# A change to a kernel

A Trainium2 kernel in Tile for eight cores. Each change is traced through the code before it is run; then its result is given, and at the end why.

## The inputs

From the reference program:

~~~python
kernel_name = 'mk_seq_preln_d1_jaxref_r4_95ad8f'
~~~

The reference program's inputs, by name, type and shape, before any split over the cores:

~~~text
L0_attn_hidden_states: bfloat16 [1, 2048, 512]
L0_attn_Wq: bfloat16 [512, 512]
L0_attn_Wk: bfloat16 [512, 512]
L0_attn_Wv: bfloat16 [512, 512]
L0_attn_Wb: bfloat16 [512, 8]
L0_attn_conv_q: bfloat16 [512, 4]
L0_attn_conv_k: bfloat16 [512, 4]
L0_attn_conv_v: bfloat16 [512, 4]
L0_attn_norm_w: bfloat16 [64]
L0_attn_Wo: bfloat16 [512, 512]
L0_ffn_gate_w: bfloat16 [16, 512]
L0_ffn_expert_up_w: bfloat16 [16, 704, 512]
L0_ffn_expert_down_w: bfloat16 [16, 512, 352]
L0_ffn_shared_up_w: bfloat16 [1408, 512]
L0_ffn_shared_down_w: bfloat16 [512, 704]
~~~

## The kernel

This version passes the check below.

~~~python
from concourse import mybir
import concourse.bass as bass
AF = mybir.ActivationFunctionType
OP = mybir.AluOpType
AX = mybir.AxisListType
BF = mybir.dt.bfloat16
F32 = mybir.dt.float32
I32 = mybir.dt.int32
G8 = [list(range(8))]
ALL = ("core_a", "core_b", "hbm")
CAP = 96
ROUNDS = (256 + CAP - 1) // CAP
def input_shard_spec():
    return {
        "L0_attn_hidden_states": (None, ALL, None),
        "L0_attn_conv_q": (ALL, None),
        "L0_attn_conv_k": (ALL, None),
        "L0_attn_conv_v": (ALL, None),
        "L0_ffn_expert_up_w": (ALL, None, None),
        "L0_ffn_expert_down_w": (ALL, None, None),
        "L0_ffn_shared_down_w": (None, ALL),
    }
def kernel(tc, ins, outs):
    nc = tc.nc
    x_d = ins["L0_attn_hidden_states"]
    out_d = outs[0]
    pid = nc.sync.partition_id()
    nosync = mybir.DependencyInfo(mybir.DependencyClass.NoSync, mybir.DependencyReason.DATA)
    cp = tc.sbuf_pool(name="const", bufs=1)
    with cp as cp, tc.sbuf_pool(name="keep", bufs=1) as kp, tc.psum_pool(name="psum", bufs=8) as pp:
        def ps(shape, dt=F32):
            return pp.tile(shape, dt, name="ps", tag="ps")
        flip = [0]
        def evac(out, in_):
            flip[0] ^= 1
            if flip[0]:
                return nc.scalar.copy(out, in_)
            return nc.vector.tensor_copy(out, in_)
        def after(inst, *earlier):
            for e in earlier:
                tc.add_manual_dep(inst.ins, e.ins.name, nosync, reason="issue order")
            return inst
        def warm(n, rhs):
            pd = ps([128, 512])
            for _ in range(n):
                nc.tensor.matmul(pd[:], onesb[:], rhs, start=True, stop=True)
        def exchange(pairs, stream, **kw):
            outs_ = [o for o, _, _ in pairs]
            with tc.collective(replica_groups=G8, shared_outs=outs_, sems=len(pairs), stream=stream) as cc:
                for sem, (o, i, pat) in zip(cc.sems, pairs):
                    kind = "rearrange" if "S" in pat.split("->")[0] else "repeat"
                    n = cc.remote_dma_broadcast_einops(o, i, remote_sem=sem, **{kind: pat})
                    cc.wait_inc(sem, n, acquire=[o])
        onesb = cp.tile([128, 128], BF, name="onesb")
        nc.gpsimd.memset(onesb[:], 1.0)
        ident = cp.tile([128, 128], BF, name="ident")
        nc.gpsimd.affine_select(
            out=ident[:], in_=onesb[:], compare_op=OP.is_equal, fill=0.0, base=0, pattern=[[-1, 128]], channel_multiplier=1
        )
        zer = cp.tile([128, 512], BF, name="zer")
        nc.vector.memset(zer[:], 0.0)
        nc.scalar.preload_act_table_set("natural_log_exp_and_others")
        eps5 = cp.tile([128, 1], F32, name="eps5")
        nc.gpsimd.memset(eps5[:], 1e-5)
        epso = cp.tile([128, 1], F32, name="epso")
        nc.gpsimd.memset(epso[:], 0.04096e-6)
        mlow = cp.tile([128, 128], BF, name="mlow")
        nc.gpsimd.memset(mlow[:], -1.0)
        nc.gpsimd.affine_select(
            out=mlow[:], in_=mlow[:], compare_op=OP.is_gt, fill=0.0, base=0, pattern=[[-1, 128]], channel_multiplier=1
        )
        mup = cp.tile([128, 128], BF, name="mup")
        nc.gpsimd.affine_select(
            out=mup[:], in_=onesb[:], compare_op=OP.is_ge, fill=0.0, base=0, pattern=[[1, 128]], channel_multiplier=-1
        )
        mupx = cp.tile([128, 128], BF, name="mupx")
        nc.gpsimd.affine_select(
            out=mupx[:], in_=onesb[:], compare_op=OP.is_gt, fill=0.0, base=0, pattern=[[1, 128]], channel_multiplier=-1
        )
        mlow64 = cp.tile([128, 64], BF, name="mlow64")
        id64 = cp.tile([128, 64], BF, name="id64")
        for lo in (0, 64):
            sl = slice(lo, lo + 64)
            nc.gpsimd.tensor_copy(mlow64[sl, :], mlow[sl, sl])
            nc.gpsimd.tensor_copy(id64[sl, :], ident[sl, sl])
        bones = cp.tile([128, 128], BF, name="bones")
        nc.gpsimd.memset(bones[:], 0.0)
        nc.gpsimd.memset(bones[0:64, 0:64], 1.0)
        nc.gpsimd.memset(bones[64:128, 64:128], 1.0)
        iota = cp.tile([128, CAP], F32, name="iota")
        nc.gpsimd.iota(iota[:], pattern=[[1, CAP]], base=1, channel_multiplier=0, allow_small_or_imprecise_dtypes=True)
        iotab = cp.tile([128, CAP], BF, name="iotab")
        nc.gpsimd.tensor_copy(iotab[:], iota[:])
        def newton_rsqrt(pool, y, v, shape):
            ti = pool.tile(shape, I32, name="nwt_i")
            t = pool.tile(shape, F32, name="nwt_t")
            nc.vector.tensor_scalar(ti[:], v.bitcast(I32), 1, None, OP.arith_shift_right)
            nc.vector.tensor_scalar(y.bitcast(I32), ti[:], -1, 0x5F3759DF, OP.mult, OP.add)
            for _ in range(3):
                nc.vector.scalar_tensor_tensor(t[:], y, -0.5, y, OP.mult, OP.mult)
                nc.vector.tensor_tensor(t[:], t[:], v, OP.mult)
                nc.vector.scalar_tensor_tensor(y, t[:], 1.5, y, OP.add, OP.mult)
        def exp_rsqrt(pool, y, v, shape, add, nm):
            t = pool.tile(shape, F32, name="lnt" + nm)
            nc.scalar.activation(t[:], v, AF.Ln, bias=add)
            return nc.scalar.activation(y, t[:], AF.Exp, scale=-0.5)
        def layernorm(pool, dst, src, nm):
            st = pool.tile([128, 2, 6], F32, name="st" + nm)
            mv = pool.tile([128, 2, 2], F32, name="mv" + nm)
            rs = pool.tile([128, 2, 2], F32, name="rs" + nm)
            for t in range(2):
                nc.vector.bn_stats(st[:, t, :], src[:, t, :])
                nc.vector.bn_aggr(mv[:, t, :], st[:, t, :])
            exp_rsqrt(pool, rs[:, :, 0], mv[:, :, 1], [128, 2], eps5[:], nm)
            nc.vector.scalar_tensor_tensor(rs[:, :, 1], mv[:, :, 0], -1.0, rs[:, :, 0], OP.mult, OP.mult)
            for t in range(2):
                nc.vector.tensor_scalar(dst[:, t, :], src[:, t, :], rs[:, t, 0:1], rs[:, t, 1:2], OP.mult, OP.add)
        def transpose_x(dst, src):
            for k2 in range(2):
                pt = ps([128, 2, 256], BF)
                for k in range(2):
                    for t in range(2):
                        kc = k2 * 2 + k
                        nc.tensor.transpose(
                            pt[:, k, t * 128 : t * 128 + 128], src[:, t, kc * 128 : kc * 128 + 128], ident[:]
                        )
                evac(dst[:, k2 * 2 : k2 * 2 + 2, :], pt[:])
        x_s = kp.tile([128, 2, 512], BF, name="x_s")
        wo = kp.tile([128, 8, 512], BF, name="wo")
        upT = kp.tile([128, 4, 2, 704], BF, name="upT")
        dnT = kp.tile([128, 2, 3, 512], BF, name="dnT")
        suT = kp.tile([128, 4, 2, 88], BF, name="suT")
        sdT = kp.tile([88, 512], BF, name="sdT")
        gT = kp.tile([128, 4, 16], BF, name="gT")
        suA = kp.tile([128, 8, 4, 2, 88], BF, name="suA")
        sdA = kp.tile([88, 8, 512], BF, name="sdA")
        kv = kp.tile([128, 8, 256], BF, name="kv")
        q = kp.tile([64, 8, 256], BF, name="q")
        beta = kp.tile([128, 8, 2], F32, name="beta")
        nwf = kp.tile([128, 1], F32, name="nwf")
        dkv = kp.tile([128, 4, 128], BF, name="dkv")
        dq = kp.tile([64, 4, 64], BF, name="dq")
        o_s = kp.tile([128, 8, 128], BF, name="o_s")
        o_r = kp.tile([128, 8, 128], BF, name="o_r")
        rows = [(0, 128), (128, 128), (256, 96), (352, 128), (480, 128), (608, 96)]
        with tc.sbuf_pool(name="raw", bufs=1) as rp:
            nc.sync.dma_start(out=x_s[:], in_=x_d[0].rearrange("(t p) d -> p t d", p=128))
            wk = rp.tile([128, 4, 512], BF, name="wk")
            wv = rp.tile([128, 4, 512], BF, name="wv")
            wq = rp.tile([128, 4, 512], BF, name="wq")
            wb = rp.tile([128, 4, 8], BF, name="wb")
            nc.scalar.dma_start(out=wk[:], in_=ins["L0_attn_Wk"][:, :].rearrange("(k p) c -> p k c", p=128))
            nc.sync.dma_start(out=wv[:], in_=ins["L0_attn_Wv"][:, :].rearrange("(k p) c -> p k c", p=128))
            nc.scalar.dma_start(out=wq[:], in_=ins["L0_attn_Wq"][:, :].rearrange("(k p) c -> p k c", p=128))
            nc.sync.dma_start(out=wb[:], in_=ins["L0_attn_Wb"][:, :].rearrange("(k p) c -> p k c", p=128))
            cvb = rp.tile([128, 2, 4], BF, name="cvb")
            nc.sync.dma_start(out=cvb[0:64, 0, :], in_=ins["L0_attn_conv_k"][:, :])
            nc.sync.dma_start(out=cvb[64:128, 0, :], in_=ins["L0_attn_conv_v"][:, :])
            nc.sync.dma_start(out=cvb[0:64, 1, :], in_=ins["L0_attn_conv_q"][:, :])
            gw = rp.tile([16, 512], BF, name="gw")
            nc.sync.dma_start(out=gw[:], in_=ins["L0_ffn_gate_w"][:, :])
            su_r = rp.tile([88, 2, 512], BF, name="su_r")
            sd_r = rp.tile([128, 4, 88], BF, name="sd_r")
            for i in range(2):
                nc.sync.dma_start(out=su_r[:, i, :], in_=ins["L0_ffn_shared_up_w"][bass.ds(pid * 88 + i * 704, 88), :])
            nc.sync.dma_start(out=sd_r[:], in_=ins["L0_ffn_shared_down_w"][:, :].rearrange("(c p) i -> p c i", p=128))
            up_r = rp.tile([128, 2, 6, 512], BF, name="up_r")
            dn_r = rp.tile([128, 2, 4, 352], BF, name="dn_r")
            for e in range(2):
                upw = ins["L0_ffn_expert_up_w"][e]
                for i, gu in ((0, 0), (3, 352)):
                    nc.sync.dma_start(
                        out=up_r[:, e, i : i + 2, :], in_=upw[gu : gu + 256, :].rearrange("(c p) d -> p c d", p=128)
                    )
                    nc.sync.dma_start(out=up_r[0:96, e, i + 2, :], in_=upw[gu + 256 : gu + 352, :])
                nc.sync.dma_start(
                    out=dn_r[:, e, :, :], in_=ins["L0_ffn_expert_down_w"][e].rearrange("(c p) i -> p c i", p=128)
                )
            nwb = rp.tile([128, 1], BF, name="nwb")
            for b in range(2):
                nc.sync.dma_start(
                    out=nwb[b * 64 : b * 64 + 64, :], in_=ins["L0_attn_norm_w"][:].rearrange("(p o) -> p o", o=1)
                )
            warm(16, zer[:])
            xn = rp.tile([128, 2, 512], BF, name="xn")
            layernorm(rp, xn, x_s, "a")
            xnT = rp.tile([128, 4, 256], BF, name="xnT")
            transpose_x(xnT, xn)
            wkv = rp.tile([128, 4, 8, 2, 64], BF, name="wkv")
            nc.vector.tensor_copy(wkv[:, :, :, 0, :], wk[:].rearrange("p k (h d) -> p k h d", d=64))
            nc.vector.tensor_copy(wkv[:, :, :, 1, :], wv[:].rearrange("p k (h d) -> p k h d", d=64))
            kv_s = rp.tile([128, 8, 256], BF, name="kv_s")
            q_s = rp.tile([64, 8, 256], BF, name="q_s")
            b_s = rp.tile([128, 8, 2], F32, name="b_s")
            pb = ps([128, 2, 8])
            for t in range(2):
                for kc in range(4):
                    nc.tensor.matmul(
                        pb[:, t, :], xnT[:, kc, t * 128 : t * 128 + 128], wb[:, kc, :], start=kc == 0, stop=kc == 3
                    )
            bt = rp.tile([128, 8, 2], F32, name="bt")
            i_bt = nc.scalar.activation(bt[:], pb[:].rearrange("p t h -> p h t"), AF.Exp, scale=-1.0)
            after(nc.scalar.preload_act_table_set("silu_and_others"), i_bt)
            nc.vector.tensor_scalar(bt[:], bt[:], 1.0, None, OP.add)
            nc.vector.reciprocal(b_s[:], bt[:])
            for h2 in range(4):
                p1 = ps([128, 2, 256])
                for i in range(2):
                    h = h2 * 2 + i
                    for kc in range(4):
                        nc.tensor.matmul(
                            p1[:, i, :],
                            wkv[:, kc, h, :, :].rearrange("p i d -> p (i d)"),
                            xnT[:, kc, :],
                            start=kc == 0,
                            stop=kc == 3,
                        )
                evac(kv_s[:, h2 * 2 : h2 * 2 + 2, :], p1[:])
            for h2 in range(4):
                p1 = ps([64, 2, 256])
                for i in range(2):
                    h = h2 * 2 + i
                    for kc in range(4):
                        i_pq = nc.tensor.matmul(
                            p1[:, i, :], wq[:, kc, h * 64 : h * 64 + 64], xnT[:, kc, :], start=kc == 0, stop=kc == 3
                        )
                evac(q_s[:, h2 * 2 : h2 * 2 + 2, :], p1[:])
            pat = "R p S f -> S p R f"
            exchange([(kv[:], kv_s[:], pat), (q[:], q_s[:], pat), (beta[:], b_s[:], pat)], "attn")
            cvf = rp.tile([128, 2, 4], F32, name="cvf")
            nc.vector.tensor_copy(cvf[:, 0, :], cvb[:, 0, :])
            nc.vector.tensor_copy(cvf[0:64, 1, :], cvb[0:64, 1, :])
            for i in range(4):
                nc.vector.tensor_scalar(dkv[:, i, :], ident[:], cvf[:, 0, i : i + 1], None, OP.mult)
                nc.vector.tensor_scalar(dq[:, i, :], ident[0:64, 0:64], cvf[0:64, 1, i : i + 1], None, OP.mult)
            for i in range(2):
                pt = ps([128, 4, 88], BF)
                for kc in range(4):
                    after(nc.tensor.transpose(pt[:, kc, :], su_r[:, i, kc * 128 : kc * 128 + 128], ident[0:88, 0:88]), i_pq)
                evac(suT[:, :, i, :], pt[:])
            pt = ps([88, 512], BF)
            for j in range(4):
                after(nc.tensor.transpose(pt[:, j * 128 : j * 128 + 128], sd_r[:, j, :], ident[:]), i_pq)
            evac(sdT[:], pt[:])
            exchange(
                [
                    (
                        suA[:].rearrange("p r k g i -> p r (k g i)"),
                        suT[:].rearrange("p k g i -> p (k g i)"),
                        "R p f -> S p R f",
                    ),
                    (sdA[:], sdT[:], "R p f -> S p R f"),
                ],
                "shared",
            )
            pt = ps([128, 4, 16], BF)
            for kc in range(4):
                after(nc.tensor.transpose(pt[:, kc, :], gw[:, kc * 128 : kc * 128 + 128], ident[0:16, 0:16]), i_pq)
            evac(gT[:], pt[:])
            for e in range(2):
                for i, (r0, rn) in enumerate(rows):
                    pt = ps([128, 4, 128], BF)
                    for kc in range(4):
                        after(nc.tensor.transpose(
                            pt[:, kc, 0:rn], up_r[0:rn, e, i, kc * 128 : kc * 128 + 128], ident[0:rn, 0:rn]
                        ), i_pq)
                    evac(upT[:, :, e, r0 : r0 + rn], pt[:, :, 0:rn])
                for c in range(3):
                    rn = rows[c][1]
                    pt = ps([128, 512], BF)
                    for j in range(4):
                        after(nc.tensor.transpose(
                            pt[0:rn, j * 128 : j * 128 + 128], dn_r[:, e, j, c * 128 : c * 128 + rn], ident[:]
                        ), i_pq)
                    evac(dnT[0:rn, e, c, :], pt[0:rn, :])
            nc.vector.tensor_scalar(nwf[:], nwb[:], 8.0, None, OP.mult)
        kvf = kv[:].rearrange("p r f -> p (r f)")
        qf = q[:].rearrange("p r f -> p (r f)")
        bet = beta[:].rearrange("p r t -> p (r t)")
        with tc.sbuf_pool(name="delta", bufs=1, reuse_waits="tile") as dp:
            for b in range(2):
                nc.sync.dma_start(
                    out=wo[b * 64 : b * 64 + 64, :, :], in_=ins["L0_attn_Wo"][:, :].rearrange("(h v) c -> v h c", v=64)
                )
            Sall = dp.tile([64, 17, 64], BF, name="Sall")
            T = [dict() for _ in range(4)]
            def tl(g, nm, shape, dt=BF, bufs=1):
                T[g][nm] = t = dp.tile(shape, dt, name=f"{nm}{g}", bufs=bufs)
                return t
            def st_conv(g):
                t0 = g * 512
                kvc = tl(g, "kvc", [128, 512])
                qc = tl(g, "qc", [64, 512])
                for src, dg, dst, M in ((kvf, dkv, kvc, 128), (qf, dq, qc, 64)):
                    pc = ps([M, 512])
                    for i in (3, 2, 1, 0):
                        s = 3 - i
                        lo = s if g == 0 else 0
                        nc.tensor.matmul(
                            pc[:, lo:512], dg[:, i, :], src[:, t0 + lo - s : t0 + 512 - s], start=i == 3, stop=i == 0
                        )
                    T[g]["silu"] = nc.scalar.activation(dst[:], pc[:], AF.Silu)
            shr = {}
            def st_ksq(g):
                kvc = T[g]["kvc"]
                ksq = tl(g, "ksq", [64, 512])
                nc.vector.tensor_tensor(ksq[:], kvc[0:64, :], kvc[0:64, :], OP.mult)
                if g == 0:
                    shr["pss"] = ps([128, 16])
                for j in range(4):
                    n = g * 4 + j
                    nc.tensor.matmul(
                        shr["pss"][:, n : n + 1], ksq[:, j * 128 : j * 128 + 128], onesb[0:64, 0:1], start=True, stop=True
                    )
            sc = dp.tile([128, 4, 16], F32, name="sc")
            def st_scal(g):
                if g:
                    return
                nc.vector.tensor_scalar(sc[:, 0, :], shr["pss"][:], 1e-6, None, OP.add)
                newton_rsqrt(dp, sc[:, 1, :], sc[:, 0, :], [128, 16])
                nc.vector.tensor_tensor(sc[:, 2, :], sc[:, 1, :], bet, OP.mult)
                nc.vector.tensor_tensor(sc[:, 3, :], sc[:, 2, :], sc[:, 1, :], OP.mult)
            def dg(g, lo=0, hi=128):
                return sc[lo:hi, 3, g * 4 : g * 4 + 4].unsqueeze(2).broadcast_to([hi - lo, 4, 64])
            def st_g(g):
                kvc = T[g]["kvc"]
                pg = T[g]["pg"] = ps([128, 2, 4, 64])
                for j in range(4):
                    h0, h1 = (slice(j * 128 + h * 64, j * 128 + h * 64 + 64) for h in range(2))
                    nc.tensor.matmul(pg[0:64, 0, j, :], kvc[0:64, h0], kvc[0:64, h0], start=True, stop=True)
                    nc.tensor.matmul(pg[64:128, 0, j, :], kvc[0:64, h1], kvc[0:64, h1], start=True, stop=True)
                    nc.tensor.matmul(pg[64:128, 1, j, :], kvc[0:64, h1], kvc[0:64, h0], start=True, stop=True)
            def st_mt(g):
                kvc, qc = T[g]["kvc"], T[g]["qc"]
                pm = ps([128, 4, 128])
                for j in range(4):
                    sl = slice(j * 128, j * 128 + 128)
                    nc.tensor.matmul(pm[:, j, :], kvc[0:64, sl], qc[:, sl], start=True, stop=True)
                MT = tl(g, "MT", [128, 4, 128])
                nc.vector.tensor_tensor(MT[:], pm[:], mup[:].unsqueeze(1).broadcast_to([128, 4, 128]), OP.mult)
            def st_n(g):
                nmask = tl(g, "nmask", [128, 4, 64])
                eng = nc.gpsimd if g > 1 else nc.vector
                eng.tensor_tensor(nmask[:], mlow64[:].unsqueeze(1).broadcast_to([128, 4, 64]), dg(g), OP.mult)
                P = tl(g, "P", [128, 4, 64], bufs=2)
                N21 = tl(g, "N21", [128, 4, 64])
                pg = T[g]["pg"]
                nc.vector.tensor_tensor(P[:], pg[:, 0], nmask[:], OP.mult)
                nc.vector.scalar_tensor_tensor(N21[64:128], pg[64:128, 1], -1.0, dg(g, 64, 128), OP.mult, OP.mult)
            TTf = dp.tile([128, 16, 128], BF, name="TTf")
            nc.gpsimd.memset(TTf[64:128, :, 0:64], 0.0)
            H = (slice(0, 64), slice(64, 128))
            def st_tr(g):
                kvc = T[g]["kvc"]
                pk = ps([128, 4, 128], BF)
                for j in range(4):
                    nc.tensor.transpose(pk[:, j, :], kvc[:, j * 128 : j * 128 + 128], ident[:])
                kvt = tl(g, "kvt", [128, 4, 128])
                nc.scalar.copy(kvt[:], pk[:])
            def st_rv(g):
                kvt = T[g]["kvt"]
                RV = tl(g, "RV", [128, 4, 128])
                eb = sc[:, 2, g * 4 : g * 4 + 4].unsqueeze(2).broadcast_to([128, 4, 64])
                nc.gpsimd.tensor_tensor(RV[:, :, 0:64], kvt[:, :, 64:128], eb, OP.mult)
                nc.gpsimd.tensor_tensor(RV[:, :, 64:128], kvt[:, :, 0:64], dg(g), OP.mult)
            def st_qse(g):
                qse = tl(g, "qse", [128, 2, 128])
                qc4 = T[g]["qc"][:].rearrange("p (r b t) -> p r b t", r=2, b=2)
                for b in range(2):
                    nc.scalar.activation(
                        qse[b * 64 : b * 64 + 64, :, :], qc4[:, :, b, :], AF.Square, scale=float(0.04096**0.5)
                    )
            def st_nt(g):
                P = T[g]["P"]
                PT = tl(g, "PT", [128, 4, 64], bufs=2)
                TT = tl(g, "TT", [128, 4, 64], bufs=2)
                pn = ps([128, 4, 64], BF)
                for j in range(4):
                    for h in H:
                        nc.tensor.transpose(pn[h, j, :], P[h, j, :], ident[h, h])
                nc.scalar.copy(PT[:], pn[:])
                nc.vector.tensor_tensor(TT[:], pn[:], id64[:].unsqueeze(1).broadcast_to([128, 4, 64]), OP.add)
            def st_sq(lv):
                def f(g):
                    P, PT = T[g]["P"], T[g]["PT"]
                    P2 = tl(g, "P", [128, 4, 64], bufs=2)
                    pa = ps([128, 4, 64])
                    for j in range(4):
                        for h in H:
                            nc.tensor.matmul(pa[h, j, :], PT[h, j, :], P[h, j, :], start=True, stop=True)
                    nc.scalar.copy(P2[:], pa[:])
                    if lv < 5:
                        PT2 = tl(g, "PT", [128, 4, 64], bufs=2)
                        pa = ps([128, 4, 64])
                        for j in range(4):
                            for h in H:
                                nc.tensor.matmul(pa[h, j, :], P[h, j, :], PT[h, j, :], start=True, stop=True)
                        if g < 3:
                            nc.scalar.copy(PT2[:], pa[:])
                        else:
                            nc.vector.tensor_copy(PT2[:], pa[:])
                return f
            def st_tt(lv):
                def f(g):
                    P, TT = T[g]["P"], T[g]["TT"]
                    if lv < 5:
                        TT2 = tl(g, "TT", [128, 4, 64], bufs=2)
                    pa = ps([128, 4, 64])
                    for j in range(4):
                        for h in H:
                            nc.tensor.matmul(pa[h, j, :], P[h, j, :], TT[h, j, :], start=True, stop=True)
                    if lv < 5:
                        nc.vector.tensor_tensor(TT2[:], pa[:], TT[:], OP.add)
                    else:
                        for h in H:
                            nc.vector.tensor_tensor(TTf[h, g * 4 : g * 4 + 4, h], pa[h], TT[h], OP.add)
                return f
            def st_x(g):
                TT, N21 = TTf[:, g * 4 : g * 4 + 4, :], T[g]["N21"]
                T11 = tl(g, "T11", [64, 4, 64])
                X = tl(g, "X", [64, 4, 64])
                pt = ps([64, 4, 64], BF)
                for j in range(4):
                    nc.tensor.transpose(pt[:, j, :], TT[0:64, j, 0:64], ident[0:64, 0:64])
                px = ps([64, 4, 64])
                for j in range(4):
                    nc.tensor.matmul(px[:, j, :], N21[64:128, j, :], TT[64:128, j, 64:128], start=True, stop=True)
                nc.scalar.copy(T11[:], pt[:])
                nc.vector.tensor_copy(X[:], px[:])
            def st_t21(g):
                T11, X = T[g]["T11"], T[g]["X"]
                px = ps([64, 4, 64])
                for j in range(4):
                    nc.tensor.matmul(px[:, j, :], T11[:, j, :], X[:, j, :], start=True, stop=True)
                nc.scalar.copy(TTf[0:64, g * 4 : g * 4 + 4, 64:128], px[:])
            def st_u(g):
                RV = T[g]["RV"]
                UW = tl(g, "UW", [128, 4, 128])
                pu = ps([128, 4, 128])
                for j in range(4):
                    nc.tensor.matmul(pu[:, j, :], TTf[:, g * 4 + j, :], RV[:, j, :], start=True, stop=True)
                nc.scalar.copy(UW[:], pu[:])
            def st_ab(g):
                UW, kvt, MT, qc = T[g]["UW"], T[g]["kvt"], T[g]["MT"], T[g]["qc"]
                pab = ps([64, 4, 2, 64])
                for j in range(4):
                    nc.tensor.matmul(pab[:, j, 0, :], UW[:, j, 64:128], kvt[:, j, 0:64], start=True, stop=True)
                    nc.tensor.matmul(pab[:, j, 1, :], kvt[:, j, 0:64], UW[:, j, 0:64], start=True, stop=True)
                AT = tl(g, "AT", [64, 4, 64])
                Bn = tl(g, "Bn", [64, 4, 64], F32)
                nc.vector.tensor_tensor(
                    AT[:], ident[0:64, 0:64].unsqueeze(1).broadcast_to([64, 4, 64]), pab[:, :, 0, :], OP.subtract
                )
                nc.scalar.copy(Bn[:], pab[:, :, 1, :])
                pqt = ps([64, 4, 128])
                for j in range(4):
                    nc.tensor.matmul(pqt[:, j, :], UW[:, j, 64:128], MT[:, j, :], start=True, stop=True)
                Qt = tl(g, "Qt", [64, 4, 128])
                nc.vector.tensor_tensor(Qt[:], qc[:].rearrange("p (j t) -> p j t", j=4), pqt[:], OP.subtract)
            def st_chain(g):
                AT, Bn = T[g]["AT"], T[g]["Bn"]
                for j in range(4):
                    n = g * 4 + j
                    if n == 0:
                        nc.vector.tensor_copy(Sall[:, 1, :], Bn[:, 0, :])
                    elif n < 15:
                        pS = ps([64, 64])
                        nc.tensor.matmul(pS[:], AT[:, j, :], Sall[:, n, :], start=True, stop=True)
                        nc.vector.tensor_tensor(Sall[:, n + 1, :], pS[:], Bn[:, j, :], OP.add)
            def st_o(g):
                UW, MT, Qt, qse = T[g]["UW"], T[g]["MT"], T[g]["Qt"], T[g]["qse"]
                po = ps([128, 2, 128])
                for j in range(4):
                    n = g * 4 + j
                    o = po[(j % 2) * 64 : (j % 2) * 64 + 64, j // 2, :]
                    nc.tensor.matmul(o, UW[:, j, 0:64], MT[:, j, :], start=True, stop=n == 0)
                    if n > 0:
                        nc.tensor.matmul(o, Sall[:, n, :], Qt[:, j, :], start=False, stop=True)
                if g == 0:
                    after(nc.scalar.preload_act_table_set("natural_log_exp_and_others"), T[3]["silu"])
                osq = tl(g, "osq", [128, 2, 128])
                nc.scalar.activation(osq[:], po[:], AF.Square)
                pn2 = ps([128, 2, 128])
                nc.tensor.matmul(pn2[:], bones[:], qse[:], start=True, stop=False)
                nc.tensor.matmul(pn2[:], bones[:], osq[:], start=False, stop=True)
                osc = tl(g, "osc", [128, 2, 128], F32)
                exp_rsqrt(dp, osc[:], pn2[:], [128, 2, 128], epso[:], f"o{g}")
                nc.vector.scalar_tensor_tensor(o_s[:, g * 2 : g * 2 + 2, :], po[:], nwf[:], osc[:], OP.mult, OP.mult)
            stages = [st_conv, st_ksq, st_g, st_mt, st_tr, st_scal, st_n, st_nt, st_rv]
            for lv in range(1, 6):
                stages += [st_sq(lv), st_tt(lv)]
            stages += [st_x, st_t21, st_u, st_qse, st_ab, st_chain, st_o]
            pre = stages.index(st_scal)
            for g in range(4):
                for f in stages[:pre]:
                    f(g)
            for f in stages[pre:]:
                for g in range(4):
                    f(g)
            exchange([(o_r[:], o_s[:], pat)], "attn")
            warm(2, o_s[:, 4:8, :].rearrange("p r t -> p (r t)"))
        with tc.sbuf_pool(name="moe", bufs=1, reuse_waits="tile") as mp, tc.sbuf_pool(
            name="moew", bufs=3, reuse_waits="tile"
        ) as wp:
            x1 = mp.tile([128, 2, 512], F32, name="x1")
            for b in range(2):
                pw = ps([128, 512])
                for h in range(8):
                    nc.tensor.matmul(
                        pw[:], o_r[b * 64 : b * 64 + 64, h, :], wo[b * 64 : b * 64 + 64, h, :], start=h == 0, stop=h == 7
                    )
                nc.vector.tensor_tensor(x1[:, b, :], pw[:], x_s[:, b, :], OP.add)
            xn2 = mp.tile([128, 2, 512], BF, name="xn2")
            layernorm(mp, xn2, x1, "b")
            xn2T = mp.tile([128, 4, 256], BF, name="xn2T")
            transpose_x(xn2T, xn2)
            lg = ps([128, 2, 16])
            for t in range(2):
                for kc in range(4):
                    nc.tensor.matmul(
                        lg[:, t, :], xn2T[:, kc, t * 128 : t * 128 + 128], gT[:, kc, :], start=kc == 0, stop=kc == 3
                    )
            mx = mp.tile([128, 2], F32, name="mx")
            nc.vector.tensor_reduce(mx[:], lg[:], AX.X, OP.max)
            ex = mp.tile([128, 2, 16], F32, name="ex")
            nc.vector.tensor_tensor(ex[:], lg[:], mx[:].unsqueeze(2).broadcast_to([128, 2, 16]), OP.subtract)
            i_exp = nc.scalar.activation(ex[:], ex[:], AF.Exp)
            after(nc.scalar.preload_act_table_set("silu_and_others"), i_exp)
            gs = mp.tile([128, 2, 8], F32, name="gs")
            nc.gpsimd.memset(gs[:], -1.0)
            nc.vector.tensor_reduce(gs[:, :, 0:4], ex[:].rearrange("p t (g k) -> p t g k", g=4), AX.X, OP.max)
            m8 = mp.tile([128, 2, 8], F32, name="m8")
            for t in range(2):
                nc.vector.max(m8[:, t, :], gs[:, t, :])
            gm = mp.tile([128, 2, 4], F32, name="gm")
            nc.vector.tensor_tensor(gm[:], gs[:, :, 0:4], m8[:, :, 1:2].broadcast_to([128, 2, 4]), OP.is_ge)
            mk = mp.tile([128, 2, 16], F32, name="mk")
            nc.vector.tensor_tensor(
                mk[:].rearrange("p t (g k) -> p t g k", g=4),
                ex[:].rearrange("p t (g k) -> p t g k", g=4),
                gm[:].unsqueeze(3).broadcast_to([128, 2, 4, 4]),
                OP.mult,
            )
            m8b = mp.tile([128, 2, 8], F32, name="m8b")
            for t in range(2):
                nc.vector.max(m8b[:, t, :], mk[:, t, :])
            sel = mp.tile([128, 2, 16], F32, name="sel")
            nc.vector.tensor_tensor(sel[:], mk[:], m8b[:, :, 3:4].broadcast_to([128, 2, 16]), OP.is_ge)
            selb = mp.tile([128, 2, 16], BF, name="selb")
            nc.vector.tensor_copy(selb[:], sel[:])
            ppos = ps([128, 3, 16])
            nc.tensor.matmul(ppos[:, 0, :], mupx[:], selb[:, 0, :], start=True, stop=True)
            nc.tensor.matmul(ppos[:, 1, :], onesb[:], selb[:, 0, :], start=True, stop=False)
            nc.tensor.matmul(ppos[:, 1, :], mupx[:], selb[:, 1, :], start=False, stop=True)
            nc.tensor.matmul(ppos[:, 2, :], onesb[:], selb[:, 0, :], start=True, stop=False)
            nc.tensor.matmul(ppos[:, 2, :], onesb[:], selb[:, 1, :], start=False, stop=True)
            posm = mp.tile([128, 2, 16], F32, name="posm")
            nc.vector.scalar_tensor_tensor(posm[:], ppos[:, 0:2, :], 1.0, sel[:], OP.add, OP.mult)
            posb = mp.tile([128, 2, 16], BF, name="posb")
            nc.vector.tensor_copy(posb[:], posm[:])
            cw = mp.tile([128, 2, 16], F32, name="cw")
            ws = mp.tile([128, 2, 2], F32, name="ws")
            def gate_weights():
                nc.vector.tensor_tensor(cw[:], sel[:], mk[:], OP.mult)
                nc.vector.tensor_reduce(ws[:, :, 0], cw[:], AX.X, OP.add)
                nc.vector.tensor_reduce(ws[:, :, 1], ex[:], AX.X, OP.add)
                nc.vector.scalar_tensor_tensor(ws[:, :, 0], ws[:, :, 1], 1e-20, ws[:, :, 0], OP.mult, OP.add)
                nc.vector.reciprocal(ws[:, :, 1], ws[:, :, 0])
                nc.vector.tensor_tensor(cw[:], cw[:], ws[:, :, 1:2].broadcast_to([128, 2, 16]), OP.mult)
            cmax = mp.tile([128, 1], F32, name="cmax")
            cnt_s = mp.tile([1, 8], F32, name="cnt_s")
            cnt_r = mp.tile([1, 8, 8], F32, name="cnt_r")
            over_f = mp.tile([1, 1], F32, name="over_f")
            over = mp.tile([1, 1], I32, name="over")
            Sel = mp.tile([128, 2, 2, 8, CAP], BF, name="Sel")
            XS = [mp.tile([128, 8, 4 * CAP], BF, name=f"XS{i}") for i in range(2)]
            XR = [mp.tile([128, 8, 4, CAP], BF, name=f"XR{i}") for i in range(2)]
            Y = [mp.tile([CAP, 8, 512], BF, name=f"Y{i}") for i in range(2)]
            YR = [mp.tile([CAP, 8, 512], BF, name=f"YR{i}") for i in range(2)]
            SelW = mp.tile([128, 2, 2, 8, CAP], BF, name="SelW")
            SWT = mp.tile([CAP, 2, 8, 2, 128], BF, name="SWT")
            aS = mp.tile([88, 8, 256], BF, name="aS")
            def build_sel(dst, i, pos):
                for b in range(2):
                    nc.vector.tensor_tensor(
                        dst[:, b, i, :, :],
                        iotab[:].unsqueeze(1).broadcast_to([128, 8, CAP]),
                        pos[:, b, i::2].unsqueeze(2).broadcast_to([128, 8, CAP]),
                        OP.is_equal,
                    )
            def build_selw(dst, i, pos):
                for b in range(2):
                    for S in range(8):
                        e = 2 * S + i
                        nc.gpsimd.tensor_scalar(
                            dst[:, b, i, S, :],
                            iotab[:],
                            pos[:, b, e : e + 1],
                            cw[:, b, e : e + 1],
                            OP.is_equal,
                            OP.mult,
                        )
            def gather(i):
                xs4 = XS[i][:].rearrange("p s (k c) -> p s k c", k=4)
                for half in range(2):
                    for kc in range(4):
                        pgt = ps([128, 4, CAP])
                        for b in range(2):
                            nc.tensor.matmul(
                                pgt[:],
                                xn2[:, b, kc * 128 : kc * 128 + 128],
                                Sel[:, b, i, half * 4 : half * 4 + 4, :],
                                start=b == 0,
                                stop=b == 1,
                            )
                        evac(xs4[:, half * 4 : half * 4 + 4, kc, :], pgt[:])
            def send_x(i, stream):
                exchange([(XR[i][:].rearrange("p r k c -> p r (k c)"), XS[i][:], pat)], stream)
            silus = []
            def expert(i):
                aT = wp.tile([128, 3, 8 * CAP], BF, name="aT", bufs=2)
                for half in range(2):
                    for c in range(3):
                        r0, rn = rows[c]
                        pg = ps([128, 4, CAP])
                        pu = ps([128, 4, CAP])
                        for pq, off in ((pg, 0), (pu, 352)):
                            for kc in range(4):
                                nc.tensor.matmul(
                                    pq[0:rn, :, :],
                                    upT[:, kc, i, off + r0 : off + r0 + rn],
                                    XR[i][:, half * 4 : half * 4 + 4, kc, :],
                                    start=kc == 0,
                                    stop=kc == 3,
                                )
                        sg = wp.tile([128, 4, CAP], BF, name="sg")
                        nc.scalar.activation(sg[0:rn], pg[0:rn], AF.Silu)
                        a_ = aT[0:rn, c, half * 4 * CAP : (half + 1) * 4 * CAP].rearrange("p (r s) -> p r s", r=4)
                        nc.vector.tensor_tensor(a_, pu[0:rn], sg[0:rn], OP.mult)
                    for r in range(half * 4, half * 4 + 4):
                        py = ps([CAP, 512])
                        for c in range(3):
                            rn = rows[c][1]
                            nc.tensor.matmul(
                                py[:], aT[0:rn, c, r * CAP : r * CAP + CAP], dnT[0:rn, i, c, :], start=c == 0, stop=c == 2
                            )
                        evac(Y[i][:, r, :], py[:])
            def send_y(i, stream):
                exchange([(YR[i][:], Y[i][:], pat)], stream)
            def build_swt(i):
                for S4 in range(0, 8, 4):
                    pt = ps([CAP, 4, 2, 128], BF)
                    for S in range(4):
                        for b in range(2):
                            nc.tensor.transpose(pt[:, S, b, :], SelW[:, b, i, S4 + S, :], ident[:])
                    evac(SWT[:, i, S4 : S4 + 4, :, :], pt[:])
            def shared_up(c0, c1):
                for c in range(c0, c1):
                    pg = ps([88, 2, 256])
                    for g_ in range(2):
                        for kc in range(4):
                            nc.tensor.matmul(
                                pg[:, g_, :], suA[:, c, kc, g_, :], xn2T[:, kc, :], start=kc == 0, stop=kc == 3
                            )
                    sg = wp.tile([88, 256], BF, name="sgs")
                    a = nc.scalar.activation(sg[:], pg[:, 0, :], AF.Silu)
                    tc.add_manual_dep(a.ins, i_exp.ins.name, nosync, reason="one table switch")
                    nc.vector.tensor_tensor(aS[:, c, :], pg[:, 1, :], sg[:], OP.mult)
            shared_up(0, 4)
            build_sel(Sel, 0, posb)
            gather(0)
            send_x(0, "x0")
            build_sel(Sel, 1, posb)
            gather(1)
            send_x(1, "x1")
            shared_up(4, 8)
            gate_weights()
            nc.vector.tensor_reduce(cmax[:], ppos[:, 2, :], AX.X, OP.max)
            nc.vector.tensor_copy(cnt_s[:], cmax[0:1, :].broadcast_to([1, 8]))
            exchange([(cnt_r[:], cnt_s[:], "R p f -> S p R f")], "cnt")
            nc.vector.tensor_reduce(over_f[:], cnt_r[:], AX.XY, OP.max)
            nc.vector.tensor_copy(over[:], over_f[:])
            for i in range(2):
                build_selw(SelW, i, posm)
            expert(0)
            send_y(0, "x0")
            for i in range(2):
                build_swt(i)
            expert(1)
            send_y(1, "x1")
            ov = nc.values_load(over[0:1, 0:1], min_val=0, max_val=256)
            pos_r = mp.tile([128, 2, 16], F32, name="pos_r")
            ROUND_IF = ROUNDS > 1
            def combine(extra):
                pys = [ps([128, 512]) for _ in range(2)]
                if extra:
                    for b in range(2):
                        for c in range(8):
                            nc.tensor.matmul(
                                pys[b][:], aS[:, c, b * 128 : b * 128 + 128], sdA[:, c, :], start=c == 0, stop=False
                            )
                for i in range(2):
                    for b in range(2):
                        for S in range(8):
                            nc.tensor.matmul(
                                pys[b][:],
                                SWT[:, i, S, b, :],
                                YR[i][:, S, :],
                                start=not extra and i == 0 and S == 0,
                                stop=i == 1 and S == 7,
                            )
                for b in range(2):
                    nc.vector.tensor_tensor(x1[:, b, :], pys[b][:], x1[:, b, :], OP.add)
            y = mp.tile([128, 2, 512], BF, name="y")
            fin = mp.tile([128, 2, 8, 512], BF, name="fin")
            combine(True)
            if ROUND_IF:
                with tc.If(ov > CAP):
                    for rd in range(1, ROUNDS):
                        nc.vector.tensor_scalar(pos_r[:], posm[:], -float(CAP * rd), None, OP.add)
                        nc.vector.tensor_copy(posb[:], pos_r[:])
                        for i in range(2):
                            build_sel(Sel, i, posb)
                            gather(i)
                            send_x(i, f"x{i}")
                            build_selw(SelW, i, pos_r)
                            build_swt(i)
                        for i in range(2):
                            expert(i)
                            send_y(i, f"x{i}")
                        combine(False)
            for b in range(2):
                nc.vector.tensor_copy(y[:, b, :], x1[:, b, :])
                exchange([(fin[:, b, :, :], y[:, b, :], "R p f -> S p R f")], f"f{b}")
                nc.sync.dma_start(
                    out=out_d[0].rearrange("(r b p) d -> b p r d", b=2, p=128)[b], in_=fin[:, b, :, :]
                )
~~~

## The check

Each version is built for the chip and then run in the instruction-level simulator with its race detector on. The run must end, and the outputs must be finite and agree with the reference within bounds. A version can fail by a data race, a semaphore race, a deadlock, NaN or inf, wrong values, a read of memory that it has not written, or a refusal by the build. The simulator fills memory that was never written with NaN and refuses most reads of bytes that still belong to an earlier tile. Tile gives a tile its slot at its first write; tiles of one tag take their slots in the order in which the code first writes them, while other ready work may be reordered; a deadlock over slots is found when the kernel is built.

## Change 1, to the kernel above

~~~diff
--- before.py
+++ after.py
@@ -100,9 +100,9 @@
                 nc.vector.scalar_tensor_tensor(t[:], y, -0.5, y, OP.mult, OP.mult)
                 nc.vector.tensor_tensor(t[:], t[:], v, OP.mult)
                 nc.vector.scalar_tensor_tensor(y, t[:], 1.5, y, OP.add, OP.mult)
-        def exp_rsqrt(pool, y, v, shape, add, nm):
+        def exp_rsqrt(pool, y, v, shape, add, nm, scale=1.0):
             t = pool.tile(shape, F32, name="lnt" + nm)
-            nc.scalar.activation(t[:], v, AF.Ln, bias=add)
+            nc.scalar.activation(t[:], v, AF.Ln, bias=add, scale=scale)
             return nc.scalar.activation(y, t[:], AF.Exp, scale=-0.5)
         def layernorm(pool, dst, src, nm):
             st = pool.tile([128, 2, 6], F32, name="st" + nm)
@@ -287,39 +287,40 @@
             def tl(g, nm, shape, dt=BF, bufs=1):
                 T[g][nm] = t = dp.tile(shape, dt, name=f"{nm}{g}", bufs=bufs)
                 return t
-            def st_conv(g):
+            def st_conv(g, nm, src, dg_, M):
                 t0 = g * 512
-                kvc = tl(g, "kvc", [128, 512])
-                qc = tl(g, "qc", [64, 512])
-                for src, dg, dst, M in ((kvf, dkv, kvc, 128), (qf, dq, qc, 64)):
-                    pc = ps([M, 512])
-                    for i in (3, 2, 1, 0):
-                        s = 3 - i
-                        lo = s if g == 0 else 0
-                        nc.tensor.matmul(
-                            pc[:, lo:512], dg[:, i, :], src[:, t0 + lo - s : t0 + 512 - s], start=i == 3, stop=i == 0
-                        )
-                    T[g]["silu"] = nc.scalar.activation(dst[:], pc[:], AF.Silu)
+                dst = tl(g, nm, [M, 512])
+                pc = ps([M, 512])
+                for i in (3, 2, 1, 0):
+                    s = 3 - i
+                    lo = s if g == 0 else 0
+                    nc.tensor.matmul(
+                        pc[:, lo:512], dg_[:, i, :], src[:, t0 + lo - s : t0 + 512 - s], start=i == 3, stop=i == 0
+                    )
+                T[g]["silu"] = nc.scalar.activation(dst[:], pc[:], AF.Silu)
+            def st_kvc(g):
+                st_conv(g, "kvc", kvf, dkv, 128)
+            def st_qc(g):
+                st_conv(g, "qc", qf, dq, 64)
             shr = {}
             def st_ksq(g):
                 kvc = T[g]["kvc"]
                 ksq = tl(g, "ksq", [64, 512])
                 nc.vector.tensor_tensor(ksq[:], kvc[0:64, :], kvc[0:64, :], OP.mult)
-                if g == 0:
-                    shr["pss"] = ps([128, 16])
-                for j in range(4):
-                    n = g * 4 + j
+                if g % 2 == 0:
+                    shr["pss"] = ps([128, 8])
+                for j in range(4):
+                    n = g % 2 * 4 + j
                     nc.tensor.matmul(
                         shr["pss"][:, n : n + 1], ksq[:, j * 128 : j * 128 + 128], onesb[0:64, 0:1], start=True, stop=True
                     )
             sc = dp.tile([128, 4, 16], F32, name="sc")
             def st_scal(g):
-                if g:
-                    return
-                nc.vector.tensor_scalar(sc[:, 0, :], shr["pss"][:], 1e-6, None, OP.add)
-                newton_rsqrt(dp, sc[:, 1, :], sc[:, 0, :], [128, 16])
-                nc.vector.tensor_tensor(sc[:, 2, :], sc[:, 1, :], bet, OP.mult)
-                nc.vector.tensor_tensor(sc[:, 3, :], sc[:, 2, :], sc[:, 1, :], OP.mult)
+                w = slice(g * 4, g * 4 + 8)
+                nc.vector.tensor_scalar(sc[:, 0, w], shr["pss"][:], 1e-6, None, OP.add)
+                newton_rsqrt(dp, sc[:, 1, w], sc[:, 0, w], [128, 8])
+                nc.vector.tensor_tensor(sc[:, 2, w], sc[:, 1, w], bet[:, w], OP.mult)
+                nc.vector.tensor_tensor(sc[:, 3, w], sc[:, 2, w], sc[:, 1, w], OP.mult)
             def dg(g, lo=0, hi=128):
                 return sc[lo:hi, 3, g * 4 : g * 4 + 4].unsqueeze(2).broadcast_to([hi - lo, 4, 64])
             def st_g(g):
@@ -340,7 +341,7 @@
                 nc.vector.tensor_tensor(MT[:], pm[:], mup[:].unsqueeze(1).broadcast_to([128, 4, 128]), OP.mult)
             def st_n(g):
                 nmask = tl(g, "nmask", [128, 4, 64])
-                eng = nc.gpsimd if g > 1 else nc.vector
+                eng = nc.gpsimd if g % 2 else nc.vector
                 eng.tensor_tensor(nmask[:], mlow64[:].unsqueeze(1).broadcast_to([128, 4, 64]), dg(g), OP.mult)
                 P = tl(g, "P", [128, 4, 64], bufs=2)
                 N21 = tl(g, "N21", [128, 4, 64])
@@ -367,8 +368,8 @@
                 qse = tl(g, "qse", [128, 2, 128])
                 qc4 = T[g]["qc"][:].rearrange("p (r b t) -> p r b t", r=2, b=2)
                 for b in range(2):
-                    nc.scalar.activation(
-                        qse[b * 64 : b * 64 + 64, :, :], qc4[:, :, b, :], AF.Square, scale=float(0.04096**0.5)
+                    nc.gpsimd.tensor_tensor(
+                        qse[b * 64 : b * 64 + 64, :, :], qc4[:, :, b, :], qc4[:, :, b, :], OP.mult
                     )
             def st_nt(g):
                 P = T[g]["P"]
@@ -457,46 +458,87 @@
                     nc.tensor.matmul(pqt[:, j, :], UW[:, j, 64:128], MT[:, j, :], start=True, stop=True)
                 Qt = tl(g, "Qt", [64, 4, 128])
                 nc.vector.tensor_tensor(Qt[:], qc[:].rearrange("p (j t) -> p j t", j=4), pqt[:], OP.subtract)
-            def st_chain(g):
+            def st_chain(g, j):
                 AT, Bn = T[g]["AT"], T[g]["Bn"]
-                for j in range(4):
-                    n = g * 4 + j
-                    if n == 0:
-                        nc.vector.tensor_copy(Sall[:, 1, :], Bn[:, 0, :])
-                    elif n < 15:
-                        pS = ps([64, 64])
-                        nc.tensor.matmul(pS[:], AT[:, j, :], Sall[:, n, :], start=True, stop=True)
-                        nc.vector.tensor_tensor(Sall[:, n + 1, :], pS[:], Bn[:, j, :], OP.add)
+                n = g * 4 + j
+                if n % 8 == 0:
+                    shr["pS"] = ps([64, 8, 64])
+                if n == 0:
+                    nc.vector.tensor_copy(Sall[:, 1, :], Bn[:, 0, :])
+                elif n < 15:
+                    pS = shr["pS"][:, n % 8, :]
+                    nc.tensor.matmul(pS, AT[:, j, :], Sall[:, n, :], start=True, stop=True)
+                    nc.vector.tensor_tensor(Sall[:, n + 1, :], pS, Bn[:, j, :], OP.add)
             def st_o(g):
-                UW, MT, Qt, qse = T[g]["UW"], T[g]["MT"], T[g]["Qt"], T[g]["qse"]
-                po = ps([128, 2, 128])
+                UW, MT, Qt = T[g]["UW"], T[g]["MT"], T[g]["Qt"]
+                po = T[g]["po"] = ps([128, 2, 128])
                 for j in range(4):
                     n = g * 4 + j
                     o = po[(j % 2) * 64 : (j % 2) * 64 + 64, j // 2, :]
                     nc.tensor.matmul(o, UW[:, j, 0:64], MT[:, j, :], start=True, stop=n == 0)
                     if n > 0:
                         nc.tensor.matmul(o, Sall[:, n, :], Qt[:, j, :], start=False, stop=True)
+                osq = tl(g, "osq", [128, 2, 128])
+                nc.scalar.activation(osq[:], po[:], AF.Square, scale=float(0.04096**-0.5))
+            def st_on(g):
+                qse, osq, po = T[g]["qse"], T[g]["osq"], T[g]["po"]
                 if g == 0:
                     after(nc.scalar.preload_act_table_set("natural_log_exp_and_others"), T[3]["silu"])
-                osq = tl(g, "osq", [128, 2, 128])
-                nc.scalar.activation(osq[:], po[:], AF.Square)
                 pn2 = ps([128, 2, 128])
                 nc.tensor.matmul(pn2[:], bones[:], qse[:], start=True, stop=False)
                 nc.tensor.matmul(pn2[:], bones[:], osq[:], start=False, stop=True)
                 osc = tl(g, "osc", [128, 2, 128], F32)
-                exp_rsqrt(dp, osc[:], pn2[:], [128, 2, 128], epso[:], f"o{g}")
-                nc.vector.scalar_tensor_tensor(o_s[:, g * 2 : g * 2 + 2, :], po[:], nwf[:], osc[:], OP.mult, OP.mult)
-            stages = [st_conv, st_ksq, st_g, st_mt, st_tr, st_scal, st_n, st_nt, st_rv]
-            for lv in range(1, 6):
-                stages += [st_sq(lv), st_tt(lv)]
-            stages += [st_x, st_t21, st_u, st_qse, st_ab, st_chain, st_o]
-            pre = stages.index(st_scal)
-            for g in range(4):
-                for f in stages[:pre]:
-                    f(g)
-            for f in stages[pre:]:
-                for g in range(4):
-                    f(g)
+                exp_rsqrt(dp, osc[:], pn2[:], [128, 2, 128], epso[:], f"o{g}", 0.04096)
+                nc.vector.scalar_tensor_tensor(
+                    o_s[:, g * 2 : g * 2 + 2, :], po[:], nwf[:], osc[:], OP.mult, OP.mult
+                )
+            def calls(a):
+                b = a + 1
+                c = []
+                def add(f, *gs):
+                    c.extend((f, g) for g in gs)
+                add(st_kvc, a, b)
+                add(st_ksq, a, b)
+                add(st_g, a, b)
+                add(st_scal, a)
+                add(st_qc, a)
+                add(st_n, a, b)
+                add(st_qc, b)
+                add(st_nt, a, b)
+                fill = {1: (st_tr, a), 2: (st_tr, b), 3: (st_mt, a), 4: (st_mt, b)}
+                for lv in range(1, 6):
+                    add(st_sq(lv), a, b)
+                    add(st_tt(lv), a, b)
+                    if lv in fill:
+                        c.append(fill[lv])
+                    if lv == 3:
+                        add(st_rv, a, b)
+                        add(st_qse, a, b)
+                add(st_x, a, b)
+                add(st_t21, a, b)
+                add(st_u, a, b)
+                add(st_ab, a)
+                c.append((lambda g: st_chain(g, 0), a))
+                c.append((lambda g: st_chain(g, 1), a))
+                add(st_ab, b)
+                c.append((lambda g: st_chain(g, 2), a))
+                c.append((lambda g: st_chain(g, 3), a))
+                c.append((lambda g: st_chain(g, 0), b))
+                add(st_o, a)
+                c.append((lambda g: st_chain(g, 1), b))
+                add(st_on, a)
+                c.append((lambda g: st_chain(g, 2), b))
+                c.append((lambda g: st_chain(g, 3), b))
+                add(st_o, b)
+                add(st_on, b)
+                return c
+            OFFSET = 8
+            c0, c1 = calls(0), calls(2)
+            for k in range(len(c0) + OFFSET):
+                if k < len(c0):
+                    c0[k][0](c0[k][1])
+                if k >= OFFSET:
+                    c1[k - OFFSET][0](c1[k - OFFSET][1])
             exchange([(o_r[:], o_s[:], pat)], "attn")
             warm(2, o_s[:, 4:8, :].rearrange("p r t -> p (r t)"))
         with tc.sbuf_pool(name="moe", bufs=1, reuse_waits="tile") as mp, tc.sbuf_pool(
~~~

### Trace

1. Hunks in order.
 - `exp_rsqrt`: new `scale=1.0`, passed to the Ln activation.
 - `st_conv` takes `nm, src, dg_, M`; `st_kvc` and `st_qc` call it. One "ps" tile per call.
 - `st_ksq`/`st_scal`: `shr["pss"]` becomes [128, 8] per pair; `sc` is written in slices `w`.
 - `st_n`: GpSimd for odd g.
 - `st_qse`: squares on GpSimd instead of ScalarE.
 - `st_chain(g, j)`: one step per call; `shr["pS"]` is a [64, 8, 64] tile made at n % 8 == 0.
 - `st_o`/`st_on`: split; `po` and `osq` kept in `T`; `osq` scaled.
 - `calls(a)` with `OFFSET = 8`: two call lists, c0 for g 0, 1 and c1 for g 2, 3, interleaved.

2. Scale arithmetic. Before: `qse` = 0.04096·q², `osq` = o², Ln bias 0.04096e-6. After: `qse` = q², `osq` = o²/0.04096, and Ln takes `scale` 0.04096. 0.04096·(Σq² + Σo²/0.04096) equals the former sum, with the same bias. `layernorm` keeps scale 1.0. This closes.

3. Convolution. `lo` is s for g == 0, and the first tap (i = 3, s = 0) covers columns 0 to 511 with `start=True`; the shorter taps add. For g = 2, src begins at 1024 − s, inside the 2048 columns. `T[3]["silu"]` is last set by `st_qc(3)`, long before `st_on(0)` reads it. Closed.

4. Index list of `calls`: 0-1 kvc, 2-3 ksq, 4-5 g, 6 scal, 7 qc a, 8-9 n, 10 qc b, 11-12 nt; level 1 is 13-17 (tr a at 17), level 2 is 18-22, level 3 is 23-31, level 4 is 32-36, level 5 is 37-40; 41-42 x, 43-44 t21, 45-46 u, 47 ab a, 48 chain(a,0), 49 chain(a,1), 50 ab b, 51 chain(a,2), 52 chain(a,3), 53 chain(b,0), 54 o a, 55 chain(b,1), 56 on a, 57 chain(b,2), 58 chain(b,3), 59 o b, 60 on b. Length 61. In trip k, c0[k] is issued, then c1[k − 8].

5. `shr["pss"]` is shared by both lists. c0 makes it at k = 2 and reads it at k = 6; c1 makes its own at k = 10 and reads it at k = 14. The two spans are disjoint. `w` is 0:8 for a = 0 and 8:16 for a = 2, and n = g % 2 * 4 + j runs 0 to 7, so `bet[:, w]` and `pss` have matching widths. The single-slot Newton tiles have their second use after the first is finished. `st_n` for g = 0 and 1 at k = 8, 9 follows the `sc` write at k = 6. Closed.

6. PSUM slots: could eight "ps" buffers be exhausted in a cycle? Early on, `pss` and two `pg` are held from k = 2 to 9, beside one temporary per call. The c1 `pg` tiles start at k = 12, after the c0 ones were read by `st_n`. Late, `pS`, the `po` tiles and a `pn2` or `pab`/`pqt` stay below eight, and no holder's reader needs more than the free slots. A [64, 8, 64] fp32 tile is 2048 bytes, one bank. No slot cycle is visible.

7. `st_qse` on GpSimd: operands are SBUF bf16, so the PSUM ban does not apply. For b = 1 the input is on partitions 0-63 and the output on 64-127. The Trainium skill's "GPSIMD Engine Reference" says each core works on its own 16 partitions for such an op, and does not say whether an operand start may differ from the output start; this stays a small uncertainty, no finding. `qse` is written at indices 30-31, before index 56.

8. The chain: does each step see its predecessor under interleaving? `st_chain` reads `Sall[:, n, :]` and writes `Sall[:, n + 1, :]`, so n = 8 (g = 2, j = 0) needs the column written by n = 7 (g = 1, j = 3). n = 7 is c0[58], issued in trip 58. n = 8 is c1[48], issued in trip 48 + 8 = 56. In relative terms chain(b,3) lies ten places after chain(a,0), while the offset is eight.

9. Run by hand.
 - k = 55: c0[55] is n = 5, writing Sall 6; c1[47] is `st_ab(2)`.
 - k = 56: c0[56] is `st_on(0)`; c1[48] is n = 8: a new `shr["pS"]`, then `nc.tensor.matmul(pS, AT[:, j, :], Sall[:, n, :], ...)` with n = 8, and Sall 9 written from it.
 - k = 57: c0[57] is n = 6, writing Sall 7 through the new `shr["pS"]`; c1[49] is n = 9, reading Sall 9.
 - k = 58: c0[58] is n = 7, and only here is `Sall[:, 8, :]` written.
 The read of Sall 8 is thus two trips before its only writer in code order.

10. Is there another writer of Sall 8? `Sall = dp.tile([64, 17, 64], ...)` gets no memset; its writers are the copy to column 1 for n = 0 and the adds for n = 1 to 14. The dependencies follow the order in which the code traces accesses, so the n = 7 write becomes a write after the read and is held behind it, on every schedule. The step n = 8 therefore reads bytes of `Sall` that hold nothing of that tile: untouched memory, or what the closed "raw" pool left there.

11. The moved `shr["pS"]`: n = 6 and 7 use columns 6 and 7 of c1's tile, which n = 14 uses later and n = 15 never does. Tile orders the rewrite of column 6, so only names mix, not data. The Trainium skill's "PSUM — Partial Sum Buffer" says a `start` matmul clears bits, not data, and each step here is a single complete matmul, so values survive.

12. Weighing. The early read of `Sall[:, 8, :]` is certain and precedes any output. Wrong values or NaN, by what those bytes hold, spread through Sall 9 onward would be its consequence if the read itself were let through. The GpSimd partition shift is only a possible build objection. The forecast is a read of memory not yet written, at the matmul for n = 8.

Verdict before the run: it reads memory that it has not written, or goes out of bounds (chance of passing: 3 in 100).

### Result

The version read memory that it had not written, or went out of bounds.

~~~text
concourse.bass_interp.WorkerFailure: Worker process crashed during simulation: 1 (exit code 1), 2 (exit code 1), 3 (exit code 1), 4 (exit code 1), 5 (exit code 1), 6 (exit code 1), 7 (exit code 1), 8 (exit code 1)
Worker 1 raised RuntimeError: Attempt to read data for sbuf tensor Sall_502 (id: 59) accessed memory that's potentially conflicting with
- wk_158 (line 148, id: 36)
(The other workers' errors are in this exception's `raised`, and on stderr.)
~~~

## Trying a fix

Steps 8 to 10 found this: the matmul for n = 8 reads `Sall[:, 8, :]` in trip 56, before its writer in trip 58. The message's `Sall_502` is that tile, and `wk_158` is the closed "raw" pool's tile whose bytes the unwritten column still overlaps.

~~~diff
--- before.py
+++ after.py
@@ -533,5 +533,5 @@
                 add(st_on, b)
                 return c
-            OFFSET = 8
+            OFFSET = 10
             c0, c1 = calls(0), calls(2)
             for k in range(len(c0) + OFFSET):
~~~

With offset 10, n = 8 comes in trip 58 after n = 7, since c0 goes first. `Sall` 8 is then written, and n = 7 still uses the first `pS`. The `pss` spans stay disjoint, at trips 2 to 6 and 12 to 16, and held PSUM tiles stay below eight. The main remaining risk is a fault hidden so far, such as the GpSimd squares of `st_qse` with differing start partitions. Chance of passing: 88 in 100.

The patched version passed the check.

The run shows that offset 10 is enough for the check; the patched version was not run on a chip. The patch cures the fault: in trip 58 n = 7 comes first, then n = 8. It also keeps n = 6 and 7 on the first `pS`, so step 11's mixing of tiles ends. It gives up two trips of interleaving and leaves no margin: one more call between chain(a, 0) and chain(b, 3) would break it.

## Why change 1 failed

The deciding rule comes from the code and the message: a tile's bytes must be written, in code order, before a matmul reads them. A read traced before its writer gets no dependency on it. Before the change, the stage loop called `st_chain` for g = 0 to 3 in turn, so each column of `Sall` was written before the next step read it.

A chip would compute with wrong values: the code makes the read precede its write, so the state entering step 8 would be stale bytes (not run).

The trace in hindsight. Steps 8 to 10 decided it: the index distance of ten against an offset of eight, then the list of writers. The result settles step 10's open choice, "untouched memory, or what the closed "raw" pool left there", for the pool's leftover.

The counts recheck: 61 calls, chain(a, 0) at 48, chain(b, 3) at 58. An offset equal to the distance suffices only because each trip issues c0's call before c1's.

Step 6 closed on a guess, "No slot cycle is visible", without a full count of the late stage; both versions bear it out, since a deadlock over slots is found when the kernel is built and both reached the simulation. Step 7's doubt over the GpSimd partition shift is settled for the check, since the patched version keeps those lines.

To carry over. When two call lists are interleaved at an offset, find each value that the second list takes from the first and compare the distance between its producer's and consumer's positions with the offset.
